# A change to a kernel

A Trainium2 kernel in raw Bass for eight cores. Each change is traced through the code before it is run; then its result is given, and at the end why.

## The inputs

From the reference program:

~~~python
kernel_name = 'mk_prb_d1_jaxref_1024_da5eb3'
def setup_inputs(seed: int = 0):
    np.random.seed(seed)
    _w = jnp.asarray
    def _L0_attn_setup():
        import jax, jax.numpy as jnp
        import numpy as np
        import math
        B, T, E, H = (2, 2048, 1024, 16)
        D = E // H
        def _l2norm(t):
            n = jnp.linalg.norm(t, axis=-1, keepdims=True)
            return t / jnp.maximum(n, 1e-12)
        key = jax.random.key(seed)
        ks = jax.random.split(key, 8)
        s = 1.0 / math.sqrt(E)
        x = jax.random.normal(ks[0], (B, T, E), dtype=jnp.float32)
        Wq = jax.random.normal(ks[1], (E, E), dtype=jnp.float32) * s
        Wk = jax.random.normal(ks[2], (E, E), dtype=jnp.float32) * s
        Wv = jax.random.normal(ks[3], (E, E), dtype=jnp.float32) * s
        Wa = jax.random.normal(ks[4], (E, H), dtype=jnp.float32) * s
        Wg = jax.random.normal(ks[5], (E, E), dtype=jnp.float32) * s
        Wo = jax.random.normal(ks[6], (E, E), dtype=jnp.float32) * s
        A_log = jnp.linspace(0.0, math.log(16.0), H, dtype=jnp.float32)
        dt_bias = jnp.zeros((H,), dtype=jnp.float32)
        rms_w = jnp.ones((D,), dtype=jnp.float32)
        return {'x': x, 'Wq': Wq, 'Wk': Wk, 'Wv': Wv, 'Wa': Wa, 'Wg': Wg, 'Wo': Wo, 'A_log': A_log, 'dt_bias': dt_bias, 'rms_w': rms_w}
    _L0_attn_in = _L0_attn_setup()
    def _L0_ffn_setup():
        import jax, jax.numpy as jnp
        import numpy as np
        EPS = 1e-05
        def rmsnorm(x):
            var = jnp.mean(jnp.square(x), axis=-1, keepdims=True)
            return x * jax.lax.rsqrt(var + 1e-06)
        def activation_quant(x):
            scale = 127.0 / jnp.clip(jnp.max(jnp.abs(x), axis=-1, keepdims=True), EPS, None)
            return jnp.clip(jnp.round(x * scale), -128, 127) / scale
        def weight_quant(w):
            scale = 1.0 / jnp.clip(jnp.mean(jnp.abs(w)), EPS, None)
            return jnp.clip(jnp.round(w * scale), -1, 1) / scale
        def bitlinear(x, w, b):
            xn = rmsnorm(x)
            xq = xn + jax.lax.stop_gradient(activation_quant(xn) - xn)
            wq = w + jax.lax.stop_gradient(weight_quant(w) - w)
            return jnp.einsum('bsi,oi->bso', xq, wq) + b
        key = jax.random.key(seed)
        k1, k2, k3 = jax.random.split(key, 3)
        B, S, D, H = (4, 2048, 1024, 4096)
        x = jax.random.normal(k1, (B, S, D), dtype=jnp.float32)
        w1 = jax.random.normal(k2, (H, D), dtype=jnp.float32) * D ** (-0.5)
        b1 = jnp.zeros((H,), dtype=jnp.float32)
        w2 = jax.random.normal(k3, (D, H), dtype=jnp.float32) * H ** (-0.5)
        b2 = jnp.zeros((D,), dtype=jnp.float32)
        return {'x': x, 'w1': w1, 'b1': b1, 'w2': w2, 'b2': b2}
    _L0_ffn_in = _L0_ffn_setup()
    _d = {
        "L0_attn_x": _L0_attn_in["x"],
        "L0_attn_Wq": _L0_attn_in["Wq"],
        "L0_attn_Wk": _L0_attn_in["Wk"],
        "L0_attn_Wv": _L0_attn_in["Wv"],
        "L0_attn_Wa": _L0_attn_in["Wa"],
        "L0_attn_Wg": _L0_attn_in["Wg"],
        "L0_attn_Wo": _L0_attn_in["Wo"],
        "L0_attn_A_log": _L0_attn_in["A_log"],
        "L0_attn_dt_bias": _L0_attn_in["dt_bias"],
        "L0_attn_rms_w": _L0_attn_in["rms_w"],
        "L0_ffn_w1": _L0_ffn_in["w1"],
        "L0_ffn_b1": _L0_ffn_in["b1"],
        "L0_ffn_w2": _L0_ffn_in["w2"],
        "L0_ffn_b2": _L0_ffn_in["b2"],
    }
    _x0 = _d["L0_attn_x"]
    _d["L0_attn_x"] = jax.random.normal(jax.random.fold_in(jax.random.key(seed), 1), (8, 4096, 1024), dtype=_x0.dtype)
    del _x0
    return _d
~~~

## The kernel

This version passes the check below. Parts that the changes do not touch are left out, as marked.

~~~python
import contextlib
import numpy as np
import ml_dtypes
import concourse.bass as bass
import concourse.mybir as mybir
from concourse.alu_op_type import AluOpType
from concourse.bass_utils import run_bass_kernel_spmd
F32 = mybir.dt.float32
BF16 = mybir.dt.bfloat16
I8 = mybir.dt.int8
I32 = mybir.dt.int32
F8 = mybir.dt.float8e4
AF = mybir.ActivationFunctionType
AX = mybir.AxisListType.X
OP = AluOpType
T, C, NCH, E, H, D, FF = 4096, 128, 32, 1024, 16, 64, 4096
NEG = -3.0e38
class Chain:
    def __init__(self, sem):
        self.sem = sem
        self.n = 0
    def on(self, inst, by=1):
        inst.then_inc(self.sem, by)
        self.n += by
def build_program():
    nc = bass.Bass("TRN2", target_bir_lowering=False,
                   detect_race_conditions=False)
    dx = nc.dram_tensor("x", [T, E], F32, kind="ExternalInput").ap()
    dWq = nc.dram_tensor("Wq", [E, E], F32, kind="ExternalInput").ap()
    dWk = nc.dram_tensor("Wk", [E, E], F32, kind="ExternalInput").ap()
    dWv = nc.dram_tensor("Wv", [E, E], F32, kind="ExternalInput").ap()
    dWg = nc.dram_tensor("Wg", [E, E], F32, kind="ExternalInput").ap()
    dWo = nc.dram_tensor("Wo", [E, E], F32, kind="ExternalInput").ap()
    dWa = nc.dram_tensor("Wa", [E, H], F32, kind="ExternalInput").ap()
    dAlog = nc.dram_tensor("A_log", [1, H], F32, kind="ExternalInput").ap()
    dDtb = nc.dram_tensor("dt_bias", [1, H], F32, kind="ExternalInput").ap()
    dRms = nc.dram_tensor("rms_w", [D, 1], F32, kind="ExternalInput").ap()
    dW1t = nc.dram_tensor("w1t", [E, FF], F32, kind="ExternalInput").ap()
    dW2t = nc.dram_tensor("w2t", [FF, E], F32, kind="ExternalInput").ap()
    dB1 = nc.dram_tensor("b1", [1, FF], F32, kind="ExternalInput").ap()
    dB2 = nc.dram_tensor("b2", [1, E], F32, kind="ExternalInput").ap()
    dTri = nc.dram_tensor("tri", [128, 128], F32, kind="ExternalInput").ap()
    dMsk = nc.dram_tensor("maskneg", [128, 128], BF16, kind="ExternalInput").ap()
    dBlkh = nc.dram_tensor("blkh", [128, 128], BF16, kind="ExternalInput").ap()
    dBlkht = nc.dram_tensor("blkht", [16, 1024], BF16, kind="ExternalInput").ap()
    dIdb = nc.dram_tensor("identb", [128, 128], BF16, kind="ExternalInput").ap()
    dIdf = nc.dram_tensor("identf", [128, 128], F32, kind="ExternalInput").ap()
    dOnp = nc.dram_tensor("onespar", [128, 2], BF16, kind="ExternalInput").ap()
    dOne1 = nc.dram_tensor("ones1", [1, 128], F32, kind="ExternalInput").ap()
    dOnec = nc.dram_tensor("onescol", [128, 1], F32, kind="ExternalInput").ap()
    dy = nc.dram_tensor("y", [T, E], F32, kind="ExternalOutput").ap()
    sXq = nc.dram_tensor("scr_xq", [T, E], BF16).ap()
    sAtt = nc.dram_tensor("scr_att", [T, E], BF16).ap()
    sG = nc.dram_tensor("scr_g", [T, E], BF16).ap()
    sW1q = nc.dram_tensor("scr_w1q", [E, FF], F8).ap()
    sW2q = nc.dram_tensor("scr_w2q", [FF, E], F8).ap()
    es = contextlib.ExitStack()
    esA = contextlib.ExitStack()
    sb = lambda n, s, dt=F32: es.enter_context(nc.sbuf_tensor(n, s, dt))
    sbA = lambda n, s, dt=F32: esA.enter_context(nc.sbuf_tensor(n, s, dt))
    psA = lambda n, s, dt=F32: esA.enter_context(nc.psum_tensor(n, s, dt))
    sem = lambda n: es.enter_context(nc.semaphore(n))
    IDB = sb("IDB", [128, 128], BF16)
    WO = sb("WO", [128, 8192], BF16)
    SXI = sb("SXI", [128, NCH])
    NEAB = sb("NEAB", [128, 16])
    coln = ["swc1", "swc1i", "swc2", "swc2i", "tt1", "tt2", "wtot"]
    COL = {n: sb("c_" + n, [128, 1]) for n in coln}
# ... lines 69 to 71 left out
    ACOL = [{n: sb("ac%d_%s" % (p, n), [128, 1]) for n in acoln}
# ... lines 73 to 77 left out
    DUMP = sbA("DUMP", [128, FF], BF16)
    TRI = sbA("TRI", [128, 128])
    MSKN = sbA("MSKN", [128, 128], BF16)
    BLKH = sbA("BLKH", [128, 128], BF16)
    BLKHT = sbA("BLKHT", [16, 1024], BF16)
    IDF = sbA("IDF", [128, 128])
    ONP = sbA("ONP", [128, 2], BF16)
    ONE1 = sbA("ONE1", [1, 128])
    ONEC = sbA("ONEC", [128, 1])
    ALOG = sbA("ALOG", [1, 16])
    DTB = sbA("DTB", [1, 16])
    RMSC = sbA("RMSC", [128, 1])
    WQ = sbA("WQ", [128, 8192], BF16)
    WK = sbA("WK", [128, 8192], BF16)
    WV = sbA("WV", [128, 8192], BF16)
    WG = sbA("WG", [128, 8192], BF16)
    WAB = sbA("WAB", [128, 128], BF16)
    WSTG = sbA("WSTG0", [128, E])
    WST = sbA("WST", [128, FF // 2])
    WQP = sbA("WQP", [128, FF // 2], I8)
    WQT = sbA("WQT", [128, FF // 2], F8)
    WABS = sbA("WABS", [128, 32])
    XCH = sbA("XCH0", [128, E])
    XN32P = [sbA("XN32_%d" % i, [128, E]) for i in range(2)]
    TRND = sbA("TRND", [128, E])
    XQI5 = sbA("XQI5", [128, 512], I32)
    XNF = sbA("XNF", [128, E], BF16)
    XQB = [sbA("XQB%d" % i, [128, E], BF16) for i in range(2)]
    QF = sbA("QF", [128, E], BF16)
    QSQ = sbA("QSQ", [128, E], BF16)
    QTF = sbA("QTF", [128, E], BF16)
    QTH = sbA("QTH", [128, E], BF16)
    KB = sbA("KB", [128, E], BF16)
    KHI = sbA("KHI", [128, E], BF16)
    KSQ = sbA("KSQ", [128, E], BF16)
    KHF = sbA("KHF", [128, E], BF16)
    KHT = sbA("KHT", [128, E], BF16)
    VB = sbA("VB", [128, E], BF16)
    GB = [sbA("GB%d" % i, [128, E], BF16) for i in range(2)]
    ATB = [sbA("ATB%d" % i, [128, E], BF16) for i in range(2)]
    EUW = sbA("EUW", [128, E])
    EBF = [sbA("EBF%d" % i, [128, 128], BF16) for i in range(4)]
    PBF = [sbA("PBF%d" % i, [128, 128], BF16) for i in range(4)]
    MSB = sbA("MSB", [64, E])
    MS128 = sbA("MS128", [128, E], BF16)
    MTMP = sbA("MTMP", [64, E])
    LA = sbA("LA", [128, 16])
    CUMT = sbA("CUMT", [128, 16])
    CUMF = sbA("CUMF", [16, 128])
    WNT = sbA("WNT", [128, 16])
    WNF = sbA("WNF", [16, 128])
    UFM = sbA("UFM", [16, 128])
    EUS = sbA("EUS", [16, 128])
    EWS = sbA("EWS", [16, 128])
    EUHI = sbA("EUHI", [16, 128], BF16)
    EULO = sbA("EULO", [16, 128], BF16)
    EWHI = sbA("EWHI", [16, 128], BF16)
    EWLO = sbA("EWLO", [16, 128], BF16)
    T16A = sbA("T16A", [16, 128])
    T16B = sbA("T16B", [16, 128])
    UFLAT = sbA("UFLAT", [1, 2048])
    EGROW = sbA("EGROW", [1, 16])
    GROW = sbA("GROW", [1, 16])
    EGC = sbA("EGC", [64, 16])
    SATT = sbA("SATT", [128, 16])
    NSA = sbA("NSA", [128, 16])
    PQS = psA("PQS", [128, 1024])
    PK = psA("PK", [128, 1024])
    PVG = psA("PVG", [128, 1024])
    PSM = psA("PSM", [128, 512])
    PSM2 = psA("PSM2", [128, 512])
    esA.close()
    sbB = lambda n, s, dt=F32: es.enter_context(nc.sbuf_tensor(n, s, dt))
    psB = lambda n, s, dt=F32: es.enter_context(nc.psum_tensor(n, s, dt))
    W1Q = sbB("W1Q", [128, 8 * FF], F8)
    W2Q = sbB("W2Q", [128, 32 * E], F8)
    B1BC = sbB("B1BC", [128, FF])
    B2BC = sbB("B2BC", [128, E])
    HG = sbB("HG", [128, FF])
    HQI = [sbB("HQI%d" % i, [128, FF], I8) for i in range(2)]
    HQB = [sbB("HQB%d" % i, [128, E], BF16) for i in range(2)]
    HQF = [sbB("HQF%d" % i, [128, E], BF16) for i in range(2)]
    XQF = [sbB("XQF%d" % i, [128, 8, 128], BF16) for i in range(2)]
    ATBB = [sbB("ATBB%d" % i, [128, E], BF16) for i in range(2)]
    GBB = [sbB("GBB%d" % i, [128, E], BF16) for i in range(2)]
    XRES = [sbB("XRES%d" % i, [128, E]) for i in range(2)]
    TH = sbB("TH", [128, E])
    GT2 = sbB("GT2", [128, E], BF16)
    ATG = sbB("ATG", [128, E], BF16)
    ATGF = sbB("ATGF", [128, E], BF16)
    XB = sbB("XB", [128, E])
    RES = sbB("RES", [128, E])
    YOUT = [sbB("YOUT%d" % i, [128, E]) for i in range(2)]
    DUMPB = sbB("DUMPB", [128, E], BF16)
    A1ALL = sbB("A1ALL", [128, NCH])
    HMX = sbB("HMX", [128, 4])
    HSS = [sbB("HSS%d" % i, [128, 4]) for i in range(2)]
    bcoln = ["mxh", "ssh", "m2h", "sqm", "r2h", "smx", "rm2", "t1", "t2"]
    BCOL = {n: sbB("b_" + n, [128, 1]) for n in bcoln}
    QS2 = [sbB("QS2_%d" % i, [128, 1]) for i in range(2)]
    A2 = [sbB("A2_%d" % i, [128, 1]) for i in range(2)]
    PH = [psB("PH%d" % i, [128, 512]) for i in range(2)]
    PY = psB("PY", [128, 1024])
    PYW = psB("PYW", [128, 1024])
    PT = [psB("PT%d" % i, [128, 1024], BF16) for i in range(2)]
    d_const, d_bias = sem("d_const"), sem("d_bias")
    d_stg, d_wst, d_x = sem("d_stg"), sem("d_wst"), sem("d_x")
    d_sxq = [sem("d_sxq0"), sem("d_sxq1")]
    d_sg = [sem("d_sg0"), sem("d_sg1")]
    d_satt = [sem("d_satt0"), sem("d_satt1")]
    d_grow, d_uflat, d_ms = sem("d_grow"), sem("d_uflat"), sem("d_ms")
# ... lines 189 to 234 left out
    s_gl = sem("s_gl")
    s_hsq, s_hmax = sem("s_hsq"), sem("s_hmax")
    s_bch, s_m2h, s_sqm, s_qs2, s_a2 = (sem("s_bch"), sem("s_m2h"), sem("s_sqm"),
                                        sem("s_qs2"), sem("s_a2"))
    s_hqi = sem("s_hqi")
    s_hqb = sem("s_hqb")
    s_pt = sem("s_pt")
    s_hqfa, s_hqfd = sem("s_hqfa"), sem("s_hqfd")
    s_th, s_gt2, s_atg, s_atgf, s_pyw, s_xb, s_res = (
        sem("s_th"), sem("s_gt2"), sem("s_atg"), sem("s_atgf"), sem("s_pyw"),
        sem("s_xb"), sem("s_res"))
    s_py = sem("s_py")
    s_yout = sem("s_yout")
    consts = [(TRI[:], dTri), (MSKN[:], dMsk), (BLKH[:], dBlkh),
              (BLKHT[:], dBlkht), (IDB[:], dIdb), (IDF[:], dIdf),
              (ONP[:], dOnp), (ONE1[:], dOne1), (ONEC[:], dOnec),
              (ALOG[:], dAlog), (DTB[:], dDtb),
              (RMSC[0:64, :], dRms), (RMSC[64:128, :], dRms)]
    NCONST = 16 * len(consts)
    W4 = [(dWk, WK), (dWq, WQ), (dWv, WV), (dWg, WG)]
    def pieces(c):
        if c < 8:
            return [("abs", 0, 2 * c + j) for j in range(2)]
        if c < 16:
            return [("quant", 0, 2 * (c - 8) + j) for j in range(2)]
        if c < 24:
            return [("abs", 1, 4 * (c - 16) + j) for j in range(4)]
        return [("quant", 1, 4 * (c - 24) + j) for j in range(4)]
    def wpiece(which, idx, src):
        if which == 0:
            i, hh = idx // 2, idx % 2
            return src[i * 128:(i + 1) * 128, hh * 2048:(hh + 1) * 2048], 2048
        return src[idx * 128:(idx + 1) * 128, :], 1024
    NABS = [0, 16, 32]
    def sp(e):
# ... lines 270 to 287 left out
        def load_x(c):
            if c:
                e.wait_ge(s_xss, c)
                e.wait_ge(s_trnd, c)
            e.dma_start(out=XCH[:], in_=dx[c * C:(c + 1) * C, :]).then_inc(d_x, 16)
        load_x(0)
        wdone = 0
        for c in range(NCH):
            if c + 1 < NCH:
                load_x(c + 1)
            for kind, which, idx in pieces(c):
                src = dW1t if which == 0 else dW2t
                if kind == "abs":
                    if wdone:
                        if idx == 0 and which == 1:
                            e.wait_ge(s_wqp, 16)
                        elif idx:
                            e.wait_ge(s_wabs, NABS[which] + idx)
                else:
                    if idx == 0:
                        e.wait_ge(s_wabs, 16 if which == 0 else 48)
                    else:
                        e.wait_ge(s_wqp, (0 if which == 0 else 16) + idx)
                sl, cw = wpiece(which, idx, src)
                e.dma_start(out=WST[:, 0:cw], in_=sl).then_inc(d_wst, 16)
# ... lines 313 to 322 left out
        for i in range(8):
            e.dma_start(out=W1Q[:, i * FF:(i + 1) * FF],
                        in_=sW1q[i * 128:(i + 1) * 128, :]).then_inc(d_w1, 16)
        def load_b(c):
            p = c % 2
            if c >= 2:
                e.wait_ge(s_ph, 8 * (c - 1))
            e.dma_start_transpose(out=XQF[p][:], in_=sXq[c * C:(c + 1) * C, :]).then_inc(d_xqf[p], 16)
            if c >= 2:
                e.wait_ge(s_gt2, c - 1)
            e.dma_start(out=GBB[p][:], in_=sG[c * C:(c + 1) * C, :]).then_inc(d_gbb[p], 16)
            if c >= 2:
                e.wait_ge(s_atg, c - 1)
            e.dma_start(out=ATBB[p][:], in_=sAtt[c * C:(c + 1) * C, :]).then_inc(d_atb[p], 16)
            if c >= 2:
                e.wait_ge(s_xb, c - 1)
            e.dma_start(out=XRES[p][:], in_=dx[c * C:(c + 1) * C, :]).then_inc(d_xres[p], 16)
        load_b(0)
        e.dma_start(out=B1BC[:], in_=dB1.broadcast_to([128, FF])).then_inc(d_bias, 16)
        e.dma_start(out=B2BC[:], in_=dB2.broadcast_to([128, E])).then_inc(d_bias, 16)
        for i in range(32):
            e.dma_start(out=W2Q[:, i * E:(i + 1) * E],
                        in_=sW2q[i * 128:(i + 1) * 128, :]).then_inc(d_w2, 16)
        for c in range(NCH + 1):
            if c + 1 < NCH:
                load_b(c + 1)
            if c >= 1:
                b = c - 1
                e.wait_ge(s_yout, b + 1)
                e.dma_start(out=dy[b * C:(b + 1) * C, :], in_=YOUT[b % 2][:]).then_inc(d_y[b % 2], 16)
        e.wait_ge(d_y[0], 16 * (NCH // 2))
        e.wait_ge(d_y[1], 16 * (NCH // 2))
    def pool(e):
        def store_xq(c):
            e.wait_ge(s_xq, c + 1)
            e.dma_start(out=sXq[c * C:(c + 1) * C, :], in_=XQB[c % 2][:]).then_inc(d_sxq[c % 2], 16)
        store_xq(0)
        wq = 0
        for c in range(NCH):
# ... lines 362 to 377 left out
            for kind, which, idx in pieces(c):
                if kind == "quant":
                    wq += 1
                    dst, cw = wpiece(which, idx, sW1q if which == 0 else sW2q)
                    e.wait_ge(s_wqp, wq)
                    e.dma_start(out=dst, in_=WQT[:, 0:cw]).then_inc(d_swq, 16)
        e.wait_ge(d_bias, 32)
        for c in range(NCH):
            e.wait_ge(d_xres[c % 2], 16 * (c // 2 + 1))
            if c:
                e.wait_ge(s_res, c)
            e.tensor_add(XB[:], XRES[c % 2][:], B2BC[:]).then_inc(s_xb, 1)
    def pe(e):
        e.wait_ge(d_const, NCONST)
# ... lines 392 to 396 left out
        for c in range(NCH):
# ... lines 398 to 407 left out
            if c:
                e.wait_ge(s_ebf, 16 * c)
            for kt in range(8):
                e.matmul(PSM[:, 32:48], XNF[:, kt * 128:(kt + 1) * 128],
                         WAB[:, kt * 16:(kt + 1) * 16], start=(kt == 0), stop=False)
            e.matmul(PSM[:, 32:48], ONE1[:], DTB[:], start=False, stop=True).then_inc(s_pwa, 1)
            if c:
                e.wait_ge(s_ms, c)
            for mm in range(8):
                for kt in range(8):
                    m = e.matmul(PK[:, mm * 128:(mm + 1) * 128],
                                 WK[:, kt * E + mm * 128: kt * E + (mm + 1) * 128],
                                 XNF[:, kt * 128:(kt + 1) * 128],
                                 start=(kt == 0), stop=(kt == 7))
            m.then_inc(s_pk, 1)
            for mm in range(8):
                for kt in range(8):
                    m = e.matmul(PQS[:, mm * 128:(mm + 1) * 128],
                                 WQ[:, kt * E + mm * 128: kt * E + (mm + 1) * 128],
                                 XNF[:, kt * 128:(kt + 1) * 128],
                                 start=(kt == 0), stop=(kt == 7))
            m.then_inc(s_pq, 1)
            if c:
                e.wait_ge(s_ao, c)
            for ns in range(2):
                for kt in range(8):
                    m = e.matmul(PVG[:, ns * 512:(ns + 1) * 512],
                                 XNF[:, kt * 128:(kt + 1) * 128],
                                 WV[:, kt * E + ns * 512: kt * E + (ns + 1) * 512],
                                 start=(kt == 0), stop=(kt == 7))
            m.then_inc(s_pv, 1)
            e.wait_ge(s_vb, c + 1)
            for ns in range(2):
                for kt in range(8):
                    m = e.matmul(PVG[:, ns * 512:(ns + 1) * 512],
                                 XNF[:, kt * 128:(kt + 1) * 128],
# ... lines 444 to 488 left out
            for i in range(8):
                m = e.transpose(PSM2.bitcast(BF16)[:, i * 128:(i + 1) * 128],
                                KHF[:, i * 128:(i + 1) * 128], IDB[:])
            m.then_inc(s_pkht, 1)
            e.wait_ge(s_kht, c + 1)
# ... lines 494 to 499 left out
            for r in range(2):
                if r:
                    e.wait_ge(s_pbf, 16 * c + 8)
                for s_ in range(8):
                    h = 8 * r + s_
                    f = h // 2
                    if h % 2 == 0:
                        m = e.matmul(PQS[:, s_ * 128:(s_ + 1) * 128],
                                     KB[0:64, f * 128:(f + 1) * 128],
                                     QF[0:64, f * 128:(f + 1) * 128],
                                     start=True, stop=True)
                    else:
                        m = e.matmul(PQS[:, s_ * 128:(s_ + 1) * 128],
                                     KHI[:, f * 128:(f + 1) * 128],
# ... lines 514 to 516 left out
                for b4 in range(2):
                    h0 = 8 * r + 4 * b4
                    PU = PSM if b4 == 0 else PSM2
                    if r:
                        e.wait_ge(s_ebf, 16 * c + 4 * b4 + 4)
                    for j in range(4):
                        h = h0 + j
                        e.matmul(PU[:, j * 128:(j + 1) * 128], ONE1[:],
                                 UFLAT[0:1, h * 128:(h + 1) * 128],
                                 start=True, stop=False)
                        m = e.matmul(PU[:, j * 128:(j + 1) * 128], IDB[:], MSKN[:],
                                     start=False, stop=True)
                    m.then_inc(s_pdec, 1)
                    e.wait_ge(s_pbf, 16 * c + h0 + 4)
                    for j in range(4):
# ... lines 532 to 535 left out
                        if h % 2 == 0:
                            e.matmul(PVG[:, h * 64:(h + 1) * 64],
                                     QTF[0:64, f * 128:(f + 1) * 128],
                                     MS128[0:64, h * 64:(h + 1) * 64],
                                     start=False, stop=True)
                        else:
                            e.matmul(PVG[:, h * 64:(h + 1) * 64],
                                     QTH[:, f * 128:(f + 1) * 128],
# ... lines 544 to 549 left out
            if c in (8, 24):
                w = 0 if c == 8 else 1
                e.wait_ge(s_wtot, w + 1)
                e.matmul(PSM[0:1, 496:497], COL["wtot"][:], ONEC[:],
# ... lines 554 to 563 left out
        e.wait_ge(d_w1, 16 * 8)
        def hidden(c, os):
            n = 8 * c + os
            if n >= 2:
                e.wait_ge(s_hb, n - 1)
            for kt in range(8):
                m = e.matmul(PH[os % 2][:], XQF[c % 2][:, kt, :],
                             W1Q[:, kt * FF + os * 512: kt * FF + (os + 1) * 512],
                             start=(kt == 0), stop=(kt == 7))
            m.then_inc(s_ph, 1)
        def bank(b, k):
            return PT[(5 * b + k) % 2]
        def turn_quarter(b, q, k):
            e.wait_ge(s_hqb, 4 * b + q + 1)
            for i in range(8):
                m = e.transpose(bank(b, k)[:, i * 128:(i + 1) * 128],
                                HQB[q % 2][:, i * 128:(i + 1) * 128], IDB[:])
            m.then_inc(s_pt, 1)
        def quarter(b, q):
            if q % 2 == 0:
                e.wait_ge(s_hqfa, 2 * b + q // 2 + 1)
            else:
                e.wait_ge(s_hqfd, 2 * b + q // 2 + 1)
            for i in range(8):
                kt = q * 8 + i
                for ns in range(2):
                    m = e.matmul(PY[:, ns * 512:(ns + 1) * 512],
                                 HQF[q % 2][:, i * 128:(i + 1) * 128],
                                 W2Q[:, kt * E + ns * 512: kt * E + (ns + 1) * 512],
                                 start=(kt == 0), stop=(kt == 31))
            m.then_inc(s_py, 1)
        for c in range(NCH + 1):
            b = c - 1
            if c < NCH:
                e.wait_ge(d_xqf[c % 2], 16 * (c // 2 + 1))
                for os in range(6):
                    hidden(c, os)
            if b >= 0:
                if b:
                    e.wait_ge(s_hqfd, 2 * b)
                    e.wait_ge(s_hqfa, 2 * b)
                turn_quarter(b, 0, 0)
            if c < NCH:
                hidden(c, 6)
            if b >= 0:
                e.wait_ge(s_atg, b + 1)
                for i in range(8):
                    m = e.transpose(bank(b, 1)[:, i * 128:(i + 1) * 128],
                                    ATG[:, i * 128:(i + 1) * 128], IDB[:])
                m.then_inc(s_pt, 1)
            if c < NCH:
                hidden(c, 7)
            if b >= 0:
                if b == 0:
                    e.wait_ge(d_w2, 16 * 32)
                e.wait_ge(s_hqfa, 2 * b + 1)
                turn_quarter(b, 1, 2)
                if b:
                    e.wait_ge(s_yout, b)
                quarter(b, 0)
                e.wait_ge(s_atgf, b + 1)
                turn_quarter(b, 2, 3)
                quarter(b, 1)
                e.wait_ge(s_hqfd, 2 * b + 1)
                turn_quarter(b, 3, 4)
                quarter(b, 2)
                if b:
                    e.wait_ge(s_res, b)
                for kt in range(8):
                    for ns in range(2):
                        m = e.matmul(PYW[:, ns * 512:(ns + 1) * 512],
                                     ATGF[:, kt * 128:(kt + 1) * 128],
                                     WO[:, kt * E + ns * 512: kt * E + (ns + 1) * 512],
                                     start=(kt == 0), stop=(kt == 7))
                m.then_inc(s_pyw, 1)
                quarter(b, 3)
    def dve(e):
        ch = Chain(s_vch)
        def step(inst):
            ch.on(inst)
        def own():
            e.wait_ge(s_vch, ch.n)
# ... lines 646 to 743 left out
        for c in range(NCH):
# ... lines 745 to 854 left out
            if c in (8, 24):
                w = 0 if c == 8 else 1
                e.wait_ge(s_wabs, 16 if w == 0 else 48)
                e.tensor_reduce(out=COL["wtot"][:], in_=WABS[:, 0:(16 if w == 0 else 32)],
                                axis=AX, op=OP.add).then_inc(s_wtot, 1)
                e.wait_ge(s_pwtot, w + 1)
                e.tensor_scalar(out=COL["tt2"][0:1, :], in0=PSM[0:1, 496:497],
                                scalar1=1.0 / (E * FF), scalar2=1e-5, op0=OP.mult,
                                op1=OP.max).then_inc(s_wmean, 1)
                e.wait_ge(s_pwmean, w + 1)
                si, so = ("swc1i", "swc1") if w == 0 else ("swc2i", "swc2")
                step(e.tensor_copy(out=COL[si][:], in_=PSM[:, 497:498]))
                own()
                e.reciprocal(out=COL[so][:], in_=COL[si][:]).then_inc(s_swc, 1)
            for kind, which, idx in pieces(c):
                if kind == "quant":
                    wq += 1
                    _, cw = wpiece(which, idx, dW1t if which == 0 else dW2t)
                    e.wait_ge(s_wqi, wq)
                    e.tensor_scalar(out=WST[:, 0:cw], in0=WQP[:, 0:cw],
# ... lines 875 to 896 left out
        e.wait_ge(d_bias, 32)
        def bias(c, os):
            n = 8 * c + os
            e.wait_ge(s_ph, n + 1)
            if c and os % 2 == 0:
                e.wait_ge(s_hqi, 4 * (c - 1) + os // 2 + 1)
            e.scalar_tensor_tensor(out=HG[:, os * 512:(os + 1) * 512], in0=PH[os % 2][:],
                                   scalar=A1ALL[:, c:c + 1],
                                   in1=B1BC[:, os * 512:(os + 1) * 512],
                                   op0=OP.mult, op1=OP.add).then_inc(s_hb, 1)
        def largest(c, pr):
            e.wait_ge(s_gl, 4 * c + pr + 1)
            e.reduce_max(out=HMX[:, pr:pr + 1], in_=HG[:, pr * 1024:(pr + 1) * 1024],
                         axis=AX, apply_absolute_value=True).then_inc(s_hmax, 1)
        SETS = (0, 2, 3, 4)
        def cast(b, q):
            n = 4 * b + q
            e.wait_ge(s_hqi, n + 1)
            if q >= 2:
                e.wait_ge(s_pt, 5 * b + SETS[q - 2] + 1)
            elif b:
                e.wait_ge(s_pt, 5 * (b - 1) + SETS[q + 2] + 1)
            e.tensor_copy(out=HQB[q % 2][:],
                          in_=HQI[b % 2][:, q * 1024:(q + 1) * 1024]).then_inc(s_hqb, 1)
        def evac_quarter(b, q):
            e.wait_ge(s_pt, 5 * b + SETS[q] + 1)
            if q == 3:
                e.wait_ge(s_py, 4 * b + 2)
            elif b:
                e.wait_ge(s_py, 4 * b)
            e.tensor_copy(out=HQF[1][:], in_=PT[(5 * b + SETS[q]) % 2][:]).then_inc(s_hqfd, 1)
        def gate(b):
            e.wait_ge(s_th, b + 1)
            e.wait_ge(d_gbb[b % 2], 16 * (b // 2 + 1))
            if b:
                e.wait_ge(s_atg, b)
            e.scalar_tensor_tensor(out=GT2[:], in0=TH[:], scalar=1.0, in1=GBB[b % 2][:],
                                   op0=OP.add, op1=OP.mult).then_inc(s_gt2, 1)
            e.wait_ge(s_gt2, b + 1)
            e.wait_ge(d_atb[b % 2], 16 * (b // 2 + 1))
            if b:
                e.wait_ge(s_pt, 5 * (b - 1) + 2)
            e.tensor_mul(ATG[:], ATBB[b % 2][:], GT2[:]).then_inc(s_atg, 1)
        def evac_att(b):
            e.wait_ge(s_pt, 5 * b + 2)
            if b:
                e.wait_ge(s_pyw, b)
            e.tensor_copy(out=ATGF[:], in_=PT[(5 * b + 1) % 2][:]).then_inc(s_atgf, 1)
        def scales(c):
            p = c % 2
            e.wait_ge(s_hmax, 4 * c + 4)
            bch.on(e.reduce_max(out=col["mxh"], in_=HMX[:], axis=AX))
            e.wait_ge(s_hsq, 4 * c + 4)
            bch.on(e.reduce_sum(out=col["ssh"], in_=HSS[p][:], axis=AX))
            e.wait_ge(s_bch, bch.n)
            e.tensor_scalar(out=col["m2h"], in0=col["ssh"], scalar1=1.0 / FF,
                            scalar2=1e-6, op0=OP.mult, op1=OP.add).then_inc(s_m2h, 1)
            e.wait_ge(s_sqm, c + 1)
            bch.on(e.reciprocal(out=col["r2h"], in_=col["sqm"]))
            e.wait_ge(s_bch, bch.n)
            bch.on(e.tensor_scalar(out=col["t1"], in0=col["mxh"], scalar1=col["r2h"],
                                   scalar2=1e-5, op0=OP.mult, op1=OP.max))
            e.wait_ge(s_bch, bch.n)
            bch.on(e.reciprocal(out=col["rm2"], in_=col["t1"]))
            e.wait_ge(s_bch, bch.n)
            if c:
                e.wait_ge(s_hqi, 4 * (c - 1))
            e.tensor_scalar(out=QS2[p][:], in0=col["rm2"], scalar1=col["r2h"],
                            scalar2=127.0, op0=OP.mult, op1=OP.mult).then_inc(s_qs2, 1)
            if c:
                e.wait_ge(s_yout, c - 1)
            e.tensor_scalar(out=A2[p][:], in0=col["t1"], scalar1=1.0 / 127.0,
                            scalar2=COL["swc2i"][:], op0=OP.mult, op1=OP.mult).then_inc(s_a2, 1)
        def finish(b):
            e.wait_ge(s_pyw, b + 1)
            e.wait_ge(s_xb, b + 1)
            if b:
                e.wait_ge(s_yout, b)
            e.tensor_add(RES[:], PYW[:], XB[:]).then_inc(s_res, 1)
            e.wait_ge(s_py, 4 * b + 4)
            e.wait_ge(s_res, b + 1)
            e.wait_ge(s_a2, b + 1)
            if b >= 2:
                e.wait_ge(d_y[b % 2], 16 * (b // 2))
            e.scalar_tensor_tensor(out=YOUT[b % 2][:], in0=PY[:], scalar=A2[b % 2][:],
                                   in1=RES[:], op0=OP.mult, op1=OP.add).then_inc(s_yout, 1)
        for c in range(NCH + 1):
            b = c - 1
            first, last = c == 0, c == NCH
            if not last:
                if c:
                    e.wait_ge(s_bch, bch.n)
                bias(c, 0)
            if not first:
                cast(b, 0)
            if not last:
                bias(c, 1)
            if not first:
                cast(b, 1)
            if not last:
                bias(c, 2)
                largest(c, 0)
                bias(c, 3)
            if not first:
                gate(b)
            if not last:
                bias(c, 4)
                largest(c, 1)
                bias(c, 5)
                bias(c, 6)
                largest(c, 2)
            if not first:
                evac_att(b)
            if not last:
                bias(c, 7)
            if not first:
                cast(b, 2)
                evac_quarter(b, 1)
            if not last:
                largest(c, 3)
            if not first:
                cast(b, 3)
            if not last:
                scales(c)
            if not first:
                evac_quarter(b, 3)
                finish(b)
    def act(e):
        e.wait_ge(s_tt1, 1)
        for i in range(8):
            e.wait_ge(d_stg, 16 * (40 + i + 1))
            e.activation(out=WO[:, i * E:(i + 1) * E], in_=WSTG[:], func=AF.Copy,
# ... lines 1029 to 1051 left out
        for c in range(NCH):
# ... lines 1053 to 1055 left out
            if c:
                e.wait_ge(s_pg, c)
            e.copy(out=XNF[:], in_=PQS[:]).then_inc(s_xnf, 1)
            e.wait_ge(s_pwa, c + 1)
            if c:
# ... lines 1061 to 1101 left out
            if c:
                e.wait_ge(s_khf, c)
            e.copy(out=EUW[:], in_=PVG[:]).then_inc(s_eu, 1)
            e.wait_ge(s_pew, c + 1)
            e.wait_ge(s_qt, c + 1)
            e.copy(out=EUW[:], in_=PVG[:]).then_inc(s_ew, 1)
            e.wait_ge(s_wnt, c + 1)
            for r in range(2):
                for b4 in range(2):
                    h0 = 8 * r + 4 * b4
                    PU = PSM if b4 == 0 else PSM2
# ... lines 1113 to 1129 left out
            for kind, which, idx in pieces(c):
                wd += 1
                _, cw = wpiece(which, idx, dW1t if which == 0 else dW2t)
                e.wait_ge(d_wst, 16 * wd)
                if kind == "abs":
# ... lines 1135 to 1140 left out
                    wabs += 1
                else:
                    e.wait_ge(s_swc, which + 1)
                    if wq:
                        e.wait_ge(d_swq, 16 * wq)
                    e.activation(out=WQP[:, 0:cw], in_=WST[:, 0:cw],
                                 func=AF.Copy,
                                 scale=COL["swc1" if which == 0 else "swc2"][:]).then_inc(s_wqi, 1)
                    wq += 1
        e.wait_ge(s_satt, NCH)
# ... lines 1151 to 1154 left out
        def gelu(c, pr):
            n = 4 * c + pr
            e.wait_ge(s_hb, 8 * c + 2 * pr + 2)
            sl = slice(pr * 1024, (pr + 1) * 1024)
            e.activation(out=HG[:, sl], in_=HG[:, sl], func=AF.Gelu).then_inc(s_gl, 1)
            e.wait_ge(s_gl, n + 1)
            if c >= 2:
                e.wait_ge(s_m2h, c - 1)
            if n:
                e.wait_ge(s_hsq, n)
            e.activation(out=DUMPB[:], in_=HG[:, sl], func=AF.Square,
                         accum_out=HSS[c % 2][:, pr:pr + 1]).then_inc(s_hsq, 1)
        def evac_quarter(b, q):
            k = 0 if q == 0 else 3
            e.wait_ge(s_pt, 5 * b + k + 1)
            if q == 2:
                e.wait_ge(s_py, 4 * b + 1)
            elif b:
                e.wait_ge(s_py, 4 * b - 1)
            e.copy(out=HQF[0][:], in_=PT[(5 * b + k) % 2][:]).then_inc(s_hqfa, 1)
        def quant(c, q):
            e.wait_ge(s_qs2, c + 1)
            e.wait_ge(s_hmax, 4 * c + q + 1)
            e.wait_ge(s_hsq, 4 * c + q + 1)
            if c >= 2:
                e.wait_ge(s_hqb, 4 * (c - 2) + q + 1)
            e.activation(out=HQI[c % 2][:, q * 1024:(q + 1) * 1024],
                         in_=HG[:, q * 1024:(q + 1) * 1024], func=AF.Copy,
                         scale=QS2[c % 2][:]).then_inc(s_hqi, 1)
        for c in range(NCH + 1):
            b = c - 1
            first, last = c == 0, c == NCH
            if not last:
                gelu(c, 0)
            if not first:
                e.wait_ge(d_gbb[b % 2], 16 * (b // 2 + 1))
                if b:
                    e.wait_ge(s_gt2, b)
                e.activation(out=TH[:], in_=GBB[b % 2][:], func=AF.Tanh,
                             scale=0.5).then_inc(s_th, 1)
            if not last:
                gelu(c, 1)
                gelu(c, 2)
            if not first:
                evac_quarter(b, 0)
            if not last:
                gelu(c, 3)
            if not first:
                evac_quarter(b, 2)
            if not last:
                e.wait_ge(s_m2h, c + 1)
                e.activation(out=BCOL["sqm"][:], in_=BCOL["m2h"][:],
                             func=AF.Sqrt).then_inc(s_sqm, 1)
                for q in range(4):
                    quant(c, q)
    with es, nc.Block() as block:
# ... lines 1211 to 1214 left out
        block.sync(sp)
    return nc
_NC_CACHE = None
def kernel(L0_attn_x, L0_attn_Wq, L0_attn_Wk, L0_attn_Wv, L0_attn_Wa,
# ... lines 1219 to 1222 left out
    B = x.shape[0]
# ... lines 1224 to 1240 left out
    base = {
# ... lines 1242 to 1247 left out
        "w2t": f32(np.asarray(L0_ffn_w2).T),
        "b1": f32(L0_ffn_b1).reshape(1, FF),
        "b2": f32(L0_ffn_b2).reshape(1, E),
        "tri": tri, "maskneg": bf16c(maskneg), "blkh": bf16c(blkh),
# ... lines 1252 to 1263 left out
    if _NC_CACHE is None:
        _NC_CACHE = build_program()
    res = run_bass_kernel_spmd(_NC_CACHE, in_maps, core_ids=list(range(B)))
    return np.stack([np.asarray(r["y"], dtype=np.float32)
                     for r in res.results])
~~~

## The check

Each version is built for the chip and then run in the instruction-level simulator with its race detector on. The run must end, and the outputs must be finite and agree with the reference within bounds. A version can fail by a data race, a semaphore race, a deadlock, NaN or inf, wrong values, a read of memory that it has not written, or a refusal by the build. The simulator fills memory that was never written with NaN and refuses most reads of bytes that still belong to an earlier tile.

## Change 1, to the kernel above

~~~diff
--- before.py
+++ after.py
@@ -155,8 +155,8 @@
     B2BC = sbB("B2BC", [128, E])
     HG = sbB("HG", [128, FF])
     HQI = [sbB("HQI%d" % i, [128, FF], I8) for i in range(2)]
-    HQB = [sbB("HQB%d" % i, [128, E], BF16) for i in range(2)]
-    HQF = [sbB("HQF%d" % i, [128, E], BF16) for i in range(2)]
+    HQB = sbB("HQB", [128, FF], BF16)
+    HQF = sbB("HQF", [128, 32, 128], BF16)
     XQF = [sbB("XQF%d" % i, [128, 8, 128], BF16) for i in range(2)]
     ATBB = [sbB("ATBB%d" % i, [128, E], BF16) for i in range(2)]
     GBB = [sbB("GBB%d" % i, [128, E], BF16) for i in range(2)]
@@ -164,7 +164,7 @@
     TH = sbB("TH", [128, E])
     GT2 = sbB("GT2", [128, E], BF16)
     ATG = sbB("ATG", [128, E], BF16)
-    ATGF = sbB("ATGF", [128, E], BF16)
+    ATGF = sbB("ATGF", [128, 8, 128], BF16)
     XB = sbB("XB", [128, E])
     RES = sbB("RES", [128, E])
     YOUT = [sbB("YOUT%d" % i, [128, E]) for i in range(2)]
@@ -179,7 +179,6 @@
     PH = [psB("PH%d" % i, [128, 512]) for i in range(2)]
     PY = psB("PY", [128, 1024])
     PYW = psB("PYW", [128, 1024])
-    PT = [psB("PT%d" % i, [128, 1024], BF16) for i in range(2)]
     d_const, d_bias = sem("d_const"), sem("d_bias")
     d_stg, d_wst, d_x = sem("d_stg"), sem("d_wst"), sem("d_x")
     d_sxq = [sem("d_sxq0"), sem("d_sxq1")]
@@ -238,10 +237,10 @@
                                         sem("s_qs2"), sem("s_a2"))
     s_hqi = sem("s_hqi")
     s_hqb = sem("s_hqb")
-    s_pt = sem("s_pt")
-    s_hqfa, s_hqfd = sem("s_hqfa"), sem("s_hqfd")
-    s_th, s_gt2, s_atg, s_atgf, s_pyw, s_xb, s_res = (
-        sem("s_th"), sem("s_gt2"), sem("s_atg"), sem("s_atgf"), sem("s_pyw"),
+    d_hqf = [sem("d_hqf%d" % i) for i in range(4)]
+    d_atgf = sem("d_atgf")
+    s_th, s_gt2, s_atg, s_pyw, s_xb, s_res = (
+        sem("s_th"), sem("s_gt2"), sem("s_atg"), sem("s_pyw"),
         sem("s_xb"), sem("s_res"))
     s_py = sem("s_py")
     s_yout = sem("s_yout")
@@ -344,6 +343,18 @@
             e.dma_start(out=W2Q[:, i * E:(i + 1) * E],
                         in_=sW2q[i * 128:(i + 1) * 128, :]).then_inc(d_w2, 16)
         for c in range(NCH + 1):
+            if c >= 1:
+                b = c - 1
+                for q in range(4):
+                    e.wait_ge(s_hqb, 4 * b + q + 1)
+                    if b:
+                        e.wait_ge(s_py, 4 * (b - 1) + q + 1)
+                    e.dma_start_transpose(out=HQF[:, q * 8:(q + 1) * 8, :],
+                                          in_=HQB[:, q * 1024:(q + 1) * 1024]).then_inc(d_hqf[q], 16)
+                e.wait_ge(s_atg, b + 1)
+                if b:
+                    e.wait_ge(s_pyw, b)
+                e.dma_start_transpose(out=ATGF[:], in_=ATG[:]).then_inc(d_atgf, 16)
             if c + 1 < NCH:
                 load_b(c + 1)
             if c >= 1:
@@ -571,24 +582,13 @@
                              W1Q[:, kt * FF + os * 512: kt * FF + (os + 1) * 512],
                              start=(kt == 0), stop=(kt == 7))
             m.then_inc(s_ph, 1)
-        def bank(b, k):
-            return PT[(5 * b + k) % 2]
-        def turn_quarter(b, q, k):
-            e.wait_ge(s_hqb, 4 * b + q + 1)
-            for i in range(8):
-                m = e.transpose(bank(b, k)[:, i * 128:(i + 1) * 128],
-                                HQB[q % 2][:, i * 128:(i + 1) * 128], IDB[:])
-            m.then_inc(s_pt, 1)
         def quarter(b, q):
-            if q % 2 == 0:
-                e.wait_ge(s_hqfa, 2 * b + q // 2 + 1)
-            else:
-                e.wait_ge(s_hqfd, 2 * b + q // 2 + 1)
+            e.wait_ge(d_hqf[q], 16 * (b + 1))
             for i in range(8):
                 kt = q * 8 + i
                 for ns in range(2):
                     m = e.matmul(PY[:, ns * 512:(ns + 1) * 512],
-                                 HQF[q % 2][:, i * 128:(i + 1) * 128],
+                                 HQF[:, kt, :],
                                  W2Q[:, kt * E + ns * 512: kt * E + (ns + 1) * 512],
                                  start=(kt == 0), stop=(kt == 31))
             m.then_inc(s_py, 1)
@@ -596,43 +596,23 @@
             b = c - 1
             if c < NCH:
                 e.wait_ge(d_xqf[c % 2], 16 * (c // 2 + 1))
-                for os in range(6):
+                for os in range(8):
                     hidden(c, os)
-            if b >= 0:
-                if b:
-                    e.wait_ge(s_hqfd, 2 * b)
-                    e.wait_ge(s_hqfa, 2 * b)
-                turn_quarter(b, 0, 0)
-            if c < NCH:
-                hidden(c, 6)
-            if b >= 0:
-                e.wait_ge(s_atg, b + 1)
-                for i in range(8):
-                    m = e.transpose(bank(b, 1)[:, i * 128:(i + 1) * 128],
-                                    ATG[:, i * 128:(i + 1) * 128], IDB[:])
-                m.then_inc(s_pt, 1)
-            if c < NCH:
-                hidden(c, 7)
             if b >= 0:
                 if b == 0:
                     e.wait_ge(d_w2, 16 * 32)
-                e.wait_ge(s_hqfa, 2 * b + 1)
-                turn_quarter(b, 1, 2)
                 if b:
                     e.wait_ge(s_yout, b)
                 quarter(b, 0)
-                e.wait_ge(s_atgf, b + 1)
-                turn_quarter(b, 2, 3)
                 quarter(b, 1)
-                e.wait_ge(s_hqfd, 2 * b + 1)
-                turn_quarter(b, 3, 4)
                 quarter(b, 2)
                 if b:
                     e.wait_ge(s_res, b)
+                e.wait_ge(d_atgf, 16 * (b + 1))
                 for kt in range(8):
                     for ns in range(2):
                         m = e.matmul(PYW[:, ns * 512:(ns + 1) * 512],
-                                     ATGF[:, kt * 128:(kt + 1) * 128],
+                                     ATGF[:, kt, :],
                                      WO[:, kt * E + ns * 512: kt * E + (ns + 1) * 512],
                                      start=(kt == 0), stop=(kt == 7))
                 m.then_inc(s_pyw, 1)
@@ -908,23 +888,13 @@
             e.wait_ge(s_gl, 4 * c + pr + 1)
             e.reduce_max(out=HMX[:, pr:pr + 1], in_=HG[:, pr * 1024:(pr + 1) * 1024],
                          axis=AX, apply_absolute_value=True).then_inc(s_hmax, 1)
-        SETS = (0, 2, 3, 4)
         def cast(b, q):
             n = 4 * b + q
             e.wait_ge(s_hqi, n + 1)
-            if q >= 2:
-                e.wait_ge(s_pt, 5 * b + SETS[q - 2] + 1)
-            elif b:
-                e.wait_ge(s_pt, 5 * (b - 1) + SETS[q + 2] + 1)
-            e.tensor_copy(out=HQB[q % 2][:],
+            if b:
+                e.wait_ge(d_hqf[q], 16 * b)
+            e.tensor_copy(out=HQB[:, q * 1024:(q + 1) * 1024],
                           in_=HQI[b % 2][:, q * 1024:(q + 1) * 1024]).then_inc(s_hqb, 1)
-        def evac_quarter(b, q):
-            e.wait_ge(s_pt, 5 * b + SETS[q] + 1)
-            if q == 3:
-                e.wait_ge(s_py, 4 * b + 2)
-            elif b:
-                e.wait_ge(s_py, 4 * b)
-            e.tensor_copy(out=HQF[1][:], in_=PT[(5 * b + SETS[q]) % 2][:]).then_inc(s_hqfd, 1)
         def gate(b):
             e.wait_ge(s_th, b + 1)
             e.wait_ge(d_gbb[b % 2], 16 * (b // 2 + 1))
@@ -935,13 +905,8 @@
             e.wait_ge(s_gt2, b + 1)
             e.wait_ge(d_atb[b % 2], 16 * (b // 2 + 1))
             if b:
-                e.wait_ge(s_pt, 5 * (b - 1) + 2)
+                e.wait_ge(d_atgf, 16 * b)
             e.tensor_mul(ATG[:], ATBB[b % 2][:], GT2[:]).then_inc(s_atg, 1)
-        def evac_att(b):
-            e.wait_ge(s_pt, 5 * b + 2)
-            if b:
-                e.wait_ge(s_pyw, b)
-            e.tensor_copy(out=ATGF[:], in_=PT[(5 * b + 1) % 2][:]).then_inc(s_atgf, 1)
         def scales(c):
             p = c % 2
             e.wait_ge(s_hmax, 4 * c + 4)
@@ -995,9 +960,13 @@
                 cast(b, 1)
             if not last:
                 bias(c, 2)
+            if not first:
+                cast(b, 2)
+            if not last:
                 largest(c, 0)
                 bias(c, 3)
             if not first:
+                cast(b, 3)
                 gate(b)
             if not last:
                 bias(c, 4)
@@ -1005,21 +974,12 @@
                 bias(c, 5)
                 bias(c, 6)
                 largest(c, 2)
-            if not first:
-                evac_att(b)
             if not last:
                 bias(c, 7)
-            if not first:
-                cast(b, 2)
-                evac_quarter(b, 1)
-            if not last:
                 largest(c, 3)
-            if not first:
-                cast(b, 3)
             if not last:
                 scales(c)
             if not first:
-                evac_quarter(b, 3)
                 finish(b)
     def act(e):
         e.wait_ge(s_tt1, 1)
@@ -1164,14 +1124,6 @@
                 e.wait_ge(s_hsq, n)
             e.activation(out=DUMPB[:], in_=HG[:, sl], func=AF.Square,
                          accum_out=HSS[c % 2][:, pr:pr + 1]).then_inc(s_hsq, 1)
-        def evac_quarter(b, q):
-            k = 0 if q == 0 else 3
-            e.wait_ge(s_pt, 5 * b + k + 1)
-            if q == 2:
-                e.wait_ge(s_py, 4 * b + 1)
-            elif b:
-                e.wait_ge(s_py, 4 * b - 1)
-            e.copy(out=HQF[0][:], in_=PT[(5 * b + k) % 2][:]).then_inc(s_hqfa, 1)
         def quant(c, q):
             e.wait_ge(s_qs2, c + 1)
             e.wait_ge(s_hmax, 4 * c + q + 1)
@@ -1195,13 +1147,7 @@
             if not last:
                 gelu(c, 1)
                 gelu(c, 2)
-            if not first:
-                evac_quarter(b, 0)
-            if not last:
                 gelu(c, 3)
-            if not first:
-                evac_quarter(b, 2)
-            if not last:
                 e.wait_ge(s_m2h, c + 1)
                 e.activation(out=BCOL["sqm"][:], in_=BCOL["m2h"][:],
                              func=AF.Sqrt).then_inc(s_sqm, 1)
~~~

### Trace

1. Hunks in order.
 - `HQB`: two [128,1024] BF16 tiles become one [128,4096]. `HQF`: two tiles become one [128,32,128].
 - `ATGF` becomes [128,8,128], same bytes.
 - `PT` (two PSUM banks, last declared) goes.
 - Semaphores `s_pt`, `s_hqfa`, `s_hqfd`, `s_atgf` go; `d_hqf[0..3]` and `d_atgf` arrive.
 - `sp`: five `dma_start_transpose` per block b, placed before `load_b(c+1)`.
 - `pe`: transposes go; `quarter` waits on `d_hqf[q]`, the Wo product on `d_atgf`; eight `hidden` calls run together.
 - `dve`: `cast` writes column slices and waits on `d_hqf[q]`; both evacuations go; casts 2 and 3 move earlier; `gate` waits on `d_atgf`.
 - `act`: its evacuations go.

2. Space. HQB and HQF grow by 4 KiB per partition each. Named second-phase tensors: W1Q and W2Q 65536, B1BC 16384, B2BC 4096, HG 16384, HQI 8192, HQB 8192, HQF 8192, XQF 4096, ATBB and GBB 8192, XRES 8192, TH 4096, GT2/ATG/ATGF 6144, XB and RES 8192, YOUT 8192, DUMPB 2048. The sum is 176128 bytes. WO adds 16384, and the small columns about 1 KiB. About 190 KiB results, against the roughly 208 KiB usable that the Trainium skill's SBUF page gives. The few left-out front tensors would need some 18 KiB; those around them are columns. PSUM shrinks, and PH, PY, PYW keep their banks since PT was last.

3. Is the new transfer legal? The Trainium skill's DMA page asks for HWDGE, an SBUF destination, a 2-byte dtype, a partition count that is a multiple of 16, and 32-byte alignment. All sources are BF16 with 128 partitions, and the issuer is `sp`. The page also names SBUF→SBUF for DmaTranspose, so an SBUF source is a known form. Alignment: the existing `XQF` is already a transpose destination. HQB and HQF precede it by multiples of 32 bytes, ATG and ATGF follow by multiples of 32, and slices step 2048 bytes. The new operands share XQF's alignment.

4. Does the layout match? `XQF[p][:]` is [128,8,128], filled from a [128,1024] block, and read as `XQF[c % 2][:, kt, :]` with features on partitions and tokens in the last dim. `HQF[:, q * 8:(q + 1) * 8, :]` from `HQB[:, q * 1024:(q + 1) * 1024]` has the same shapes. For q=2, i=3, kt=19: `HQF[:, 19, :]` holds hidden columns 2432..2559, which pair with W2Q block 19. ATGF with kt pairs with WO block kt likewise. The removed transposes produced these same tiles, so values stay equal; int8 codes are exact in BF16.

5. Could two transposing streams overlap? The same DMA page warns that streams from SP and ACT together corrupt silently. In this phase `load_b` and the new transposes all issue from `sp`; `act` and `pool` show no transpose. That is one stream.

6. HQB, write and reuse. `cast(0,q)` waits `s_hqi` ≥ q+1, with no previous reader. The transpose waits `s_hqb` ≥ q+1. For b=5, `cast(5,2)` waits `d_hqf[2]` ≥ 80, the full count of blocks 0..4, so the DMA has finished reading. The transpose then waits `s_hqb` ≥ 23. Casts are issued q=0..3, matching 4b+q+1. Closed both ways.

7. HQF, write and reuse. The transpose for b=5, q=2 waits `s_py` ≥ 4·4+3 = 19, which is quarter(4,2) done. The PE page says matmuls complete in program order, so the increment on the last matmul covers the quarter. quarter(5,2) waits `d_hqf[2]` ≥ 96, all six transfers. Closed.

8. ATG and ATGF. `gate(b)` waits `d_atgf` ≥ 16b before writing ATG; the transfer waits `s_atg` ≥ b+1 and `s_pyw` ≥ b; the Wo product waits `d_atgf` ≥ 16(b+1). At b=0 nothing earlier reads either tile. Closed.

9. Can two DMAs fill one count? Transfer b+1 on `d_hqf[q]` needs `cast(b+1,q)`, which itself waited for 16(b+1). Transfer b+1 on `d_atgf` needs `gate(b+1)`, which waited likewise. At most one is in flight per semaphore, so every waited multiple of 16 has one meaning.

10. Deadlock, first trip. SP at c=0 issues `load_b(1)` with no transposes. PE runs hidden(0,0..7), paced by `s_hb`; DVE biases block 0; ACT finishes quant(0,0..3). At c=1, SP waits `s_hqb` 1..4. DVE reaches those after bias(1,0..3), each fed by hidden(1,·) from the XQF already requested. gate(0) needs TH(0), which ACT issues after gelu(1,0), needing only bias(1,0) and bias(1,1). So `s_atg` reaches 1 and SP proceeds to `load_b(2)`.

11. Does the SP reordering close a cycle in a middle trip, c=10, b=9? SP waits `s_hqb` 37..40, then `s_atg` 10. DVE's casts need `d_hqf` ≥ 144, issued by SP in trip 9, and hidden(10), whose XQF was requested in trip 9. SP's `s_py` waits reach 36, PE trip 9; `s_pyw` 9 likewise. Those quarters depend on trip-9 transposes and `s_yout` 8. `load_b(11)` then needs `s_ph` 80, `s_gt2` 10, `s_atg` 10 and `s_xb` 10. Pool's tenth add needs `s_res` 9, from DVE trip 9. The store needs `s_yout` 10, from finish(9), after PE quarters whose inputs were already issued. No backward edge.

12. Does PE running all eight `hidden` first block anyone? hidden(c,7) waits on bias(c,5). Before it DVE has casts, gate and largest, none needing PE trip-c quarters. DVE's `scales` needs ACT's gelu and sqrt only; ACT no longer waits on PE. Last trip, c=32: casts of 31, gate, five transfers, quarters, finish and store; `quant(31)` came in ACT trip 31. It ends.

13. What went with the removed blocks? PE's `s_hqfa` wait also ordered it after ACT's WO writes. That order remains: `d_hqf` follows `s_hqb`, which follows `s_hqi` from ACT. HMX, HSS, QS2, A2 and PY keep their printed waits; PY reuse still has `s_yout`.

14. Phase change. HQB, HQF and later tensors land on other first-phase bytes. SP's barrier around `W1Q` loading is left out. HQB's first write follows `s_hqi`, hidden(0) and XQF(0), all behind SP's unseen lines; HQF's follow on SP itself. No printed line shows a hole.

15. Forecast. The riskiest new access is the SP transpose overwriting HQF while PE may still use the old block; `e.wait_ge(s_py, 4 * (b - 1) + q + 1)` closes it. HQB's reuse is closed by `d_hqf[q]` ≥ 16b. What remains is the unseen barrier and the builder's acceptance of an SBUF-source transpose, with no printed evidence against either. The version is expected to pass.

Verdict before the run: it passes the check (chance of passing: 77 in 100).

### Result

The version passed the check. It also gave the right result on a Trainium2 chip.

## Why change 1 passed

A near version failed with a semaphore race:

~~~text
SemaphoreRace: PE (I-12432) waits for semaphore $232 d_hqf >= 16, which can be met by SP (I-31345) (incremented it to 16) and also by SP (I-31351) (incremented it to 64): on hardware the wait may pass after either.
~~~

From that version to this one:

~~~diff
--- before.py
+++ after.py
@@ -238,5 +238,5 @@
     s_hqi = sem("s_hqi")
     s_hqb = sem("s_hqb")
-    d_hqf = sem("d_hqf")
+    d_hqf = [sem("d_hqf%d" % i) for i in range(4)]
     d_atgf = sem("d_atgf")
     s_th, s_gt2, s_atg, s_pyw, s_xb, s_res = (
@@ -351,5 +351,5 @@
                         e.wait_ge(s_py, 4 * (b - 1) + q + 1)
                     e.dma_start_transpose(out=HQF[:, q * 8:(q + 1) * 8, :],
-                                          in_=HQB[:, q * 1024:(q + 1) * 1024]).then_inc(d_hqf, 16)
+                                          in_=HQB[:, q * 1024:(q + 1) * 1024]).then_inc(d_hqf[q], 16)
                 e.wait_ge(s_atg, b + 1)
                 if b:
@@ -584,5 +584,5 @@
             m.then_inc(s_ph, 1)
         def quarter(b, q):
-            e.wait_ge(d_hqf, 16 * (4 * b + q + 1))
+            e.wait_ge(d_hqf[q], 16 * (b + 1))
             for i in range(8):
                 kt = q * 8 + i
@@ -893,5 +893,5 @@
             e.wait_ge(s_hqi, n + 1)
             if b:
-                e.wait_ge(d_hqf, 16 * (4 * (b - 1) + q + 1))
+                e.wait_ge(d_hqf[q], 16 * b)
             e.tensor_copy(out=HQB[:, q * 1024:(q + 1) * 1024],
                           in_=HQI[b % 2][:, q * 1024:(q + 1) * 1024]).then_inc(s_hqb, 1)
~~~

The easiest place to break was the count that tells PE a quarter of `HQF` has landed. SP issues four quarter transposes per block without waiting for one to finish before the next, so all four can be in flight together.

The passing version gives each quarter its own semaphore: `.then_inc(d_hqf[q], 16)`, waited on as `e.wait_ge(d_hqf[q], 16 * (b + 1))`. On one `d_hqf[q]` the next increment needs `cast(b+1, q)`, and that cast first waits `d_hqf[q]` ≥ 16(b+1). So only one transfer per semaphore is ever in flight.

The near version put all four on one `d_hqf`. Its message says PE's wait for `d_hqf >= 16` can be met by SP's I-31345, which took the count to 16, and by I-31351, which took it to 64; at 16 per transfer, these are the first and fourth quarters of block 0. The Trainium skill's DMA page gives the deciding rule: completion is not FIFO per issuing engine, and DMAs in flight that share a semaphore can fill each other's count, so one semaphore is needed per in-flight slot. `quarter(0, 0)` could then read `HQF` before it had landed. The near version on a chip: not run.

The trace in hindsight. The forecast was right. Step 9 decided it: at most one transfer in flight per semaphore, the property the near version lacked; step 7 closed `HQF` reuse.

A false claim, step 12: `scales` does not need "ACT's gelu and sqrt only". For c ≥ 1 it also waits for `s_hqi` ≥ 4(c-1), from ACT's `quant`, and for `s_yout` ≥ c-1, from DVE itself; both counts come from earlier trips, so no outcome turns on it. In step 10, "with no transposes" holds only of the five new ones, since `load_b(1)` issues its own transpose into `XQF`.

Step 2 rested on left-out front tensors, step 14 on SP's left-out lines before `W1Q`, step 15 on the builder accepting an SBUF-source transpose. The build and simulator pass settle the space and acceptance doubts, and the chip's right result supports the layout of step 4.

To carry over. When a change issues several DMAs back to back and a consumer waits for each one separately, check that each in-flight DMA has its own semaphore and that the next increment on it is ordered after the consumer's wait for the last, or after the last increment itself.
